# A change to a kernel

A Trainium2 kernel in raw Bass. Each change is traced through the code before it is run; then its result is given, and at the end why.

## The inputs

From the reference program:

~~~python
kernel_name = 'mk_vit_tower_d2_tok_img768_r4_d709d2'
~~~

The reference program's inputs, by name, type and shape:

~~~text
x: float32 [64, 3, 64, 64]
L0_tok_gamma: float32 [3840]
L0_tok_beta: float32 [3840]
L0_tok_W: float32 [3840, 192]
L0_tok_b: float32 [192]
L0_attn_qkv_w: float32 [576, 192]
L0_attn_qkv_b: float32 [576]
L0_attn_out_w: float32 [192, 192]
L0_attn_out_b: float32 [192]
L0_ffn_router_w: float32 [192, 8]
L0_ffn_router_b: float32 [8]
L0_ffn_w1: float32 [8, 192, 288]
L0_ffn_b1: float32 [8, 288]
L0_ffn_w2: float32 [8, 288, 192]
L0_ffn_b2: float32 [8, 192]
L1_attn_ln1_w: float32 [192]
L1_attn_ln1_b: float32 [192]
L1_attn_ln2_w: float32 [192]
L1_attn_ln2_b: float32 [192]
L1_attn_decay: float32 [192]
L1_attn_first: float32 [192]
L1_attn_Wk_a: float32 [192, 192]
L1_attn_Wv_a: float32 [192, 192]
L1_attn_Wr_a: float32 [192, 192]
L1_attn_Wo_a: float32 [192, 192]
L1_attn_Wk_f: float32 [768, 192]
L1_attn_Wv_f: float32 [192, 768]
L1_attn_Wr_f: float32 [192, 192]
L1_ffn_Wg: float32 [8, 192]
L1_ffn_bg: float32 [8]
L1_ffn_Wqkv: float32 [576, 192]
L1_ffn_bqkv: float32 [576]
L1_ffn_Wproj: float32 [192, 192]
L1_ffn_bproj: float32 [192]
L1_ffn_A: float32 [8, 16, 192]
L1_ffn_ba: float32 [8, 16]
L1_ffn_Bm: float32 [8, 576, 16]
L1_ffn_bb: float32 [8, 576]
~~~

## The kernel

This version passes the check below. Parts that the changes do not touch are left out, as marked.

~~~python
from contextlib import ExitStack
import numpy as np
from concourse import mybir
F32 = mybir.dt.float32
F16 = mybir.dt.float16
ALU = mybir.AluOpType
ACT = mybir.ActivationFunctionType
AX = mybir.AxisListType.X
P = 128
C = 192
CB = C - P
SEQ = 16
NT = 8
TOK = NT * P
HALF = TOK // 2
# ... lines 16 to 19 left out
E = 8
HID = 288
NCH = E * HID // P
# ... lines 23 to 26 left out
WS = 16.0
# ... lines 28 to 30 left out
K_ID = 0
# ... lines 32 to 36 left out
K_N = K_TRI + E * E
C_QB0, C_B1, C_LN1WA, C_LN1WB, C_LN1BA, C_LN1BB, C_LN2WA, C_LN2WB, C_LN2BA, C_LN2BB, C_DECA, C_DECB, \
    C_FIRA, C_FIRB, C_BA, C_QB1 = 0, 5, 23, 24, 25, 26, 27, 28, 29, 30, 31, 32, 33, 34, 35, 36
C_N = 41
# ... lines 41 to 45 left out
    LATE[_name] = _at
    _at += _width
LATE_N = _at
EARLY = {"qkv0": 0, "out0": 3 * C, "router": 4 * C}
EARLY_N = 4 * C + E
FULL_N = 6 * C + 3 * C + 3 * C
# ... lines 52 to 66 stand in the diff
        self.latest, self.count, self.total = {}, {}, 0
    def add(self, name, bank=None, by=None, at=None, counted=True):
        if bank is None:
            bank = self.total % 8
        self.bank[name] = bank
        self.before[name] = self.latest.get(bank)
        self.latest[bank] = name
        by = by or f"bank_free{bank}"
        self.count[by] = at or self.count.get(by, 0) + 1
        self.release[name] = (by, self.count[by])
        if counted:
            self.total += 1
            self.done[name] = self.total
def plan_fills():
# ... lines 81 to 85 left out
        for pr in pairs:
# ... lines 87 to 100 left out
    def attention(a):
        for step, hf in ATTENTION_ORDER:
# ... lines 103 to 115 left out
            elif step in ("values0", "values1"):
                for g in range(4):
                    f.add(("va", a, hf, int(step[-1]), g), by="v_dve_ready" if g % 2 == 0 else "v_act_ready")
                f.add(("vb", a, hf, int(step[-1])), by="v_act_ready")
            else:
                for i in range(4 if step in ("st", "ot") else 2):
                    f.add((step, a, hf, i), by={"st": "st_ready", "pt": "pt_ready", "ot": "os_ready"}.get(step))
    attention(0)
    for u in range(UNITS + 1):
        if u < UNITS:
            for n, _, _ in unit_chunks(u):
                f.add(("h", n), bank=n % 4, by="gelu_ready")
            if u == 0:
# ... lines 129 to 134 stand in the diff
            if u == 2:
                for hf in range(2):
                    f.add(("ct", hf), bank=4 + hf, by="ct_ready")
# ... lines 138 to 146 stand in the diff
    kvr(("k", 0), ("v", 0))
    norm("mix1", (2, 3))
    kvr(("k", 1))
    for b in range(3):
        for i in range(2):
            f.add(("gap", b, i), by="gap_read")
        if b == 0:
            kvr(("k", 2))
        for i in range(3):
            f.add(("over", b, i), by="ew_ready")
# ... lines 157 to 162 left out
    for pr in range(4):
# ... lines 164 to 169 left out
    for pr in range(2):
# ... lines 171 to 173 left out
    for pr in range(2):
        f.add(("kv", 0, pr))
    for pr in range(2):
        f.add(("r", 1, pr), by="tanh_ready")
    for pr in range(2):
# ... lines 179 to 190 left out
def build(nc, tok_x, tok_w, tok_wh, tok_g, tok_bt, tok_b, early, moe1, moe2, moe_b2, late, full, cols, rows, consts,
          out):
    f = plan_fills()
    with ExitStack() as ctx:
        def sb(name, shape, dt=F32):
            return ctx.enter_context(nc.sbuf_tensor(name, shape, dt))
        def sem(name):
            return ctx.enter_context(nc.semaphore(name))
        H = sb("H", [P, NT, C])
        K = sb("K", [P, K_N])
        col = sb("col", [P, C_N])
# ... lines 202 to 226 left out
        b2s = sb("b2s", [E, C])
        T_WORDS = 6144
        T = sb("T", [P, T_WORDS])
        BW = HALF + 1
        RW = 3 * BW
        R = sb("R", [P, 14 * RW])
        Q = sb("Q", [P, 6144])
        PS = ctx.enter_context(nc.psum_tensor("PS", [P, 8, 512], F32))
        def bank(name):
            return PS[:, f.bank[name], :]
        Z = T[:, 0:NT * C].rearrange("p (t n) -> p t n", t=NT)
# ... lines 238 to 255 left out
        m1a = R[:, 16384:16384 + M1].bitcast(F16).rearrange("p (l n) -> p l n", l=2)
        m1b = R[:, 16384 + M1:16384 + 2 * M1].bitcast(F16).rearrange("p (l n) -> p l n", l=2)
        m2 = sb("m2", [P, 2, NCH * C], F16)
# ... lines 259 to 266 left out
        O_hi = Q[:, 5376:5888].bitcast(F16).rearrange("p (t k n) -> p t k n", t=4, k=2)
        O_lo = Q[:, 5888:6144].bitcast(F16).rearrange("p (t n) -> p t n", t=4)
        smx = sb("smx", [P, 2, 3, 2 * NH])
        ranks = [v.rearrange("p (l t e f) -> p l t e f", l=2, t=NT, e=E) for v in (Q[:, 5120:6144], R[:, 20480:21504])]
        ge = [Q[:, 512 * i:512 * i + 512] for i in range(3)]
# ... lines 272 to 277 stand in the diff
        sy_bl = Q[:, 1280:1536].bitcast(F16)
        sy_hi = (sy_ah[:, 0:HALF], sy_bh, sy_ah[:, HALF:TOK])
        sy_lo = (sy_al[:, 0:HALF], sy_bl, sy_al[:, HALF:TOK])
        kfr = [Q[:, 1536 + 512 * i:2048 + 512 * i] for i in range(2)]
        kfs = [R[:, 512 * i:512 + 512 * i] for i in range(2)]
        kfh = Q[:, 3072:4608].bitcast(F16).rearrange("p (m n) -> p m n", m=6)
        kfl = Q[:, 4608:6144].bitcast(F16).rearrange("p (m n) -> p m n", m=6)
        kfh = (kfh, R[:, 8192:9728].bitcast(F16).rearrange("p (m n) -> p m n", m=6))
        kfl = (kfl, R[:, 9728:11264].bitcast(F16).rearrange("p (m n) -> p m n", m=6))
        tr_ = R[:, 2048:2048 + 4 * 2 * C].rearrange("p (r n) -> p r n", r=4)
# ... lines 288 to 301 left out
        loaded = {n: sem("in_" + n) for n in ("consts", "cols", "tokg", "early", "moe", "late", "full", "b2")}
# ... lines 303 to 307 left out
        psum_filled = sem("psum_filled")
        bank_free = [sem(f"bank_free{i}") for i in range(8)]
# ... lines 310 to 326 left out
        wlo = sem("wlo")
# ... lines 328 to 335 left out
        p_ready = sem("p_ready")
        pt_ready = sem("pt_ready")
        os_ready = sem("os_ready")
        ot_ready = sem("ot_ready")
        gate_ready = sem("gate_ready")
# ... lines 341 to 346 stand in the diff
        prod_ready = sem("prod_ready")
        re_ready = sem("re_ready")
        M_ready = sem("M_ready")
        ev_ready = sem("ev_ready")
        ew_ready = sem("ew_ready")
# ... lines 352 to 357 left out
        sq_ready = sem("sq_ready")
        kf_ready = sem("kf_ready")
        tanh_ready = sem("tanh_ready")
        ce_ready = sem("ce_ready")
        hw_ready = sem("hw_ready")
# ... lines 363 to 369 stand in the diff
        moe_pieces = []
        for a in range(0, M1, 576):
            moe_pieces.append((raw_m1a[:, a:a + 576], m1a[:, 0, a:a + 576], m1a[:, 1, a:a + 576], WS))
        for a in range(0, M1, 576):
            moe_pieces.append((raw_m1b[:, a:a + 576], m1b[:, 0, a:a + 576], m1b[:, 1, a:a + 576], WS))
# ... lines 375 to 383 stand in the diff
            late_pieces.append((raw_lb[:, a:b], late_b[:, 0, a:b], late_b[:, 1, a:b], WS))
        FW = 6 * C
        for a, b, s in ((0, 576, WS), (576, FW, WS), (FW, FW + 576, 1.0), (FW + 576, FULL_N, WS)):
            late_pieces.append((raw_f[:, a:b], fullp[:, 0, a:b], fullp[:, 1, a:b], s))
        NM, NL, N1 = len(moe_pieces), len(late_pieces), 2 * M1 // 576
        @block.sync
        def _(sp):
            sp.dma_start(K[:], consts).then_inc(loaded["consts"], 16)
            sp.dma_start(gbt[:, 0:32], tok_g).then_inc(loaded["tokg"], 16)
            sp.dma_start(gbt[:, 32:64], tok_bt).then_inc(loaded["tokg"], 16)
            sp.dma_start(tok_in[0], tok_x[0]).then_inc(x_in[0], 16)
            for k in (3, 0, 4, 1):
                sp.dma_start(raw_w[:, k], tok_w[:, k]).then_inc(tokw_in[k], 16)
            sp.dma_start(tok_in[1], tok_x[1]).then_inc(x_in[1], 16)
            for k in (5, 2):
                sp.dma_start(raw_w[:, k], tok_w[:, k]).then_inc(tokw_in[k], 16)
            sp.dma_start(raw_wh, tok_wh).then_inc(tokw_in[6], 16)
            sp.dma_start(tokb[:], tok_b).then_inc(loaded["cols"], 16)
            sp.dma_start(col[:], cols).then_inc(loaded["cols"], 16)
            sp.dma_start(rowr[:], rows).then_inc(loaded["cols"], 16)
            sp.dma_start(tok_in[2], tok_x[2]).then_inc(x_in[2], 16)
            sp.dma_start(raw_early, early).then_inc(loaded["early"], 16)
            sp.dma_start(b2s[:], moe_b2).then_inc(loaded["b2"], 16)
            for t in range(3, NT):
                sp.wait_ge(tokn_ready, t - 2)
                sp.dma_start(tok_in[t % 3], tok_x[t]).then_inc(x_in[t % 3], 16)
            sp.wait_ge(tokw_ready, 1)
            sp.wait_ge(act_step, 2)
            sp.wait_ge(folded, 3)
            sp.wait_ge(bank_free[f.bank["beta"]], f.release["beta"][1])
# ... lines 414 to 422 stand in the diff
                sp.dma_start(out[:, 2 * pr:2 * pr + 2, :], H[:, 2 * pr:2 * pr + 2, :]).then_inc(out_done, 16)
            sp.wait_ge(out_done, 4 * 16)
        @block.gpsimd
        def _(pool):
            nc.gpsimd.memset(mhalf[:], -0.5)
# ... lines 428 to 432 left out
            def one_over_std(n, t, w=1):
                pool.wait_ge(var_ready, n + 1)
                nc.gpsimd.tensor_scalar(ve[:, t:t + w], mv[:, t:t + w, 1], EPS, None, ALU.add).then_inc(pool_step, 1)
                steps[0] += 1
                pool.wait_ge(pool_step, steps[0])
                nc.gpsimd.tensor_tensor(rstd[:, t:t + w], ve[:, t:t + w], mhalf[:, 0:w], ALU.pow).then_inc(rstd_ready, 1)
            def low_part(n, raw, hi, lo):
                pool.wait_ge(whi, n + 1)
                nc.gpsimd.tensor_tensor(lo, raw, hi, ALU.subtract).then_inc(wlo, 1)
# ... lines 442 to 470 left out
            for t in range(4, NT):
                one_over_std(n, t)
                n += 1
            for i, (raw, hi, lo, _) in enumerate(moe_pieces):
                if i == 11:
                    for t in (0, 2):
                        one_over_std(n, t, 2)
                        n += 1
                low_part(i, raw, hi, lo)
            for t in (4, 6):
                one_over_std(n, t, 2)
# ... lines 482 to 496 stand in the diff
                                        ALU.mult).then_inc(ev_ready, 1)
            def denominator(b):
                pool.wait_ge(ew_ready, 3 * b + 3)
                pool.wait_ge(state_ready, b + 1)
                ef, eb = start(Mf, b), start(Mb, b, 1)
# ... lines 502 to 515 left out
        def _(act):
            hn = [0]
            def filled(name):
                act.wait_ge(psum_filled, f.done[name])
            def x_high(phase, pairs_=range(4)):
                for pr in pairs_:
                    name = ("x", phase, pr)
                    filled(name)
                    nc.scalar.activation(X_hi[:, 2 * pr:2 * pr + 2],
                                         bank(name).rearrange("p (t k n) -> p t k n", t=2, k=2),
                                         ACT.Copy).then_inc(hi_ready, 1)
                    hn[0] += 1
            def tok_norm(t):
                act.wait_ge(nbias_ready, t + 1)
                x, n, s_, b = tok_in[t % 3], tx_n[t % 2], rstd[:, t:t + 1], nbias[:, t % 2:t % 2 + 1]
                nc.scalar.activation(n[:, 0:FEAT], x, ACT.Identity, scale=s_, bias=b).then_inc(tokn_ready, 1)
            act.wait_ge(loaded["tokg"], 32)
# ... lines 533 to 542 left out
            nc.scalar.activation(wf[:, 6], raw_wh[:, 0], ACT.Copy, scale=gbt[:, 30:31]).then_inc(act_step, 1)
            nc.scalar.activation(wf[:, 7], raw_wh[:, 1], ACT.Copy, scale=gbt[:, 31:32]).then_inc(act_step, 1)
            tok_norm(1)
            for t in range(NT):
                for i in range(2):
# ... lines 548 to 551 left out
                    nc.scalar.activation(tx_f[t % 2][:, 4 * i:4 * i + 4, :], bank(name), ACT.Copy).then_inc(
# ... lines 553 to 555 left out
                if t == 0:
                    act.wait_ge(loaded["cols"], 48)
                    nc.scalar.activation(col16[:], col[:], ACT.Copy, scale=WS).then_inc(cols_ready, 1)
                    act.wait_ge(loaded["consts"], 16)
                    nc.scalar.activation(id16[:], K[:, K_ID:K_ID + P], ACT.Copy).then_inc(cols_ready, 1)
                    act.wait_ge(const_ready, 1)
                    for a, b, s_ in ((R_OUT, C, WS * WS), (R_RT, E, WS), (R_PJ, C, WS * WS), (R_GT, E, WS)):
                        nc.scalar.activation(row2[0:1, a:a + b], rowr[:, a:a + b], ACT.Copy,
                                             scale=s_).then_inc(cols_ready, 1)
                if t in (1, 2):
                    act.wait_ge(loaded["early"], 16)
                    w = (early_a, early_b)[t - 1]
                    nc.scalar.activation(w[:, 0, :], raw_early[:, t - 1], ACT.Copy, scale=WS).then_inc(wearly, 1)
                if t in (4, 6):
                    x_high("attn0", (t // 2 - 2,))
            def high_part(raw, hi, lo, scale):
                nc.scalar.activation(hi, raw, ACT.Copy, scale=scale).then_inc(act_step, 1)
                ast[0] += 1
                nc.scalar.activation(raw, raw, ACT.Copy, scale=scale).then_inc(whi, 1)
            ast = [2]
            def x_high_affine(phase, pairs_):
                for pr in pairs_:
                    act.wait_ge(xf_ready, xf[0] + 1)
                    xf[0] += 1
                    nc.scalar.activation(X_hi[:, 2 * pr:2 * pr + 2], xt_f[phase][:, pr], ACT.Copy).then_inc(hi_ready, 1)
                    hn[0] += 1
            xf = [0]
            def attention(a, before, spare=lambda step: None):
                cb = C_QB0 if a == 0 else C_QB1
                def values(hf, hl):
                    for g in (1, 3):
                        name = ("va", a, hf, hl, g)
                        filled(name)
                        nc.scalar.activation(VA[:, hl, 8 * g:8 * g + 8, :],
                                             bank(name).bitcast(F16).rearrange("p (s n) -> p s n", s=8),
                                             ACT.Copy).then_inc(v_act_ready, 1)
                    name = ("vb", a, hf, hl)
                    filled(name)
                    nc.scalar.activation(VB[:, hl], bank(name).bitcast(F16).rearrange("p (s n) -> p s n", s=16),
                                         ACT.Copy).then_inc(v_act_ready, 1)
                for step, hf in ATTENTION_ORDER:
                    if (step, hf) in before:
                        before[step, hf]()
                    if step == "qkv":
# ... lines 600 to 602 left out
                        for i, (s, o, m) in enumerate(SLOTS):
                            name = ("qkv", a, hf, s)
                            filled(name)
                            nc.scalar.activation(pairs[s][0:m, 0, :], bank(name)[0:m], ACT.Identity,
                                                 bias=col16[0:m, cb + i:cb + i + 1]).then_inc(hi_ready, 1)
# ... lines 608 to 614 left out
                    elif step == "pt":
                        for pr in range(2):
                            name = (step, a, hf, pr)
                            filled(name)
                            nc.scalar.activation(PT[:, 0, pr], bank(name)[:, 0:3 * P].rearrange("p (k n) -> p k n", k=3),
                                                 ACT.Copy).then_inc(hi_ready, 1)
                            hn[0] += 1
                    elif step == "ot":
                        for pr in range(2):
                            act.wait_ge(os_ready, 4 * (2 * a + hf) + 2 * pr + 2)
                            ts = slice(2 * pr, 2 * pr + 2)
                            nc.scalar.activation(O_hi[:, ts, 0], OS[:, ts, 0], ACT.Copy).then_inc(act_step, 1)
                            ast[0] += 1
                            nc.scalar.activation(O_hi[0:CB, ts, 1], OS[0:CB, ts, 1], ACT.Copy).then_inc(hi_ready, 1)
# ... lines 629 to 634 left out
            def moe_high(step):
                for _ in range(spare_pieces.get(step, 0)):
                    if mp[0] < NM:
                        if mp[0] in (0, N1):
                            act.wait_ge(loaded["moe"], 16 if mp[0] == 0 else 32)
# ... lines 640 to 642 left out
            lp = [0]
            def late_high():
                if lp[0] < NL:
                    if lp[0] == 0:
                        act.wait_ge(loaded["late"], 16)
                    if lp[0] == 2 * len(late_cuts):
                        act.wait_ge(loaded["full"], 16)
                    high_part(*late_pieces[lp[0]])
                    lp[0] += 1
            for u in range(UNITS):
                for n, c, slot in unit_chunks(u):
                    filled(("h", n))
                    if n >= 3:
                        act.wait_ge(hp_ready, n - 2)
                    b = col[:, C_B1 + c:C_B1 + c + 1]
                    nc.scalar.activation(ge[n % 3], bank(("h", n)), ACT.Gelu, bias=b,
                                         scale=1.0 / WS).then_inc(act_step, 1)
                    ast[0] += 1
                    if u >= 2:
                        filled(("y", u - 2, 1))
                    nc.scalar.activation(hgh[slot], bank(("h", n)), ACT.Gelu, bias=b,
                                         scale=1.0 / WS).then_inc(gelu_ready, 1)
                if u == 0:
                    x_high("moe", (2, 3))
                    act.wait_ge(gmax_ready, 1)
                    nc.scalar.activation(gat[:, 1], gat[:, 1], ACT.Exp).then_inc(exp_ready, 1)
                if u == 3:
                    for hf in range(2):
                        name = ("ct", hf)
# ... lines 672 to 684 stand in the diff
                    dst, fn, sc = {"k": (rK, ACT.Copy, 1 / WS), "v": (rV, ACT.Copy, 1 / WS),
                                   "r": (rT, ACT.Tanh, 0.5 / WS)}[n]
                    filled(name)
                    nc.scalar.activation(start(dst, block), bank(name), fn, scale=sc).then_inc(kvr_ready, 1)
            def decays(b):
                dec = C_DECB if b == 1 else C_DECA
                for i, (e1, e2) in enumerate(((start(E1f, b), start(E2f, b)), (start(E1b, b), start(E2b, b)))):
                    name = ("gap", b, i)
                    filled(name)
                    nc.scalar.activation(e2, bank(name), ACT.Relu, bias=col[:, dec:dec + 1]).then_inc(act_step, 1)
                    ast[0] += 1
                    nc.scalar.activation(e1, bank(name), ACT.Relu, bias=ndec[:, b % 2:b % 2 + 1],
                                         scale=-1.0).then_inc(gap_read, 1)
                    act.wait_ge(act_step, ast[0])
                    nc.scalar.activation(e2, e2, ACT.Exp, scale=-1.0).then_inc(re_ready, 1)
                    act.wait_ge(gap_read, 2 * b + i + 1)
                    nc.scalar.activation(e1, e1, ACT.Exp, scale=-1.0).then_inc(re_ready, 1)
            def weights(b):
                fir = C_FIRB if b == 1 else C_FIRA
                for i, e in enumerate((start(Mf, b), start(Mb, b, 1), start(rK, b))):
# ... lines 705 to 707 left out
                    nc.scalar.activation(e, bank(name), ACT.Exp, bias=u).then_inc(ew_ready, 1)
            def sy_high(b):
                act.wait_ge(sy_ready, 2 * b + 1)
                nc.scalar.activation(sy_hi[b], start(E1b, b), ACT.Copy).then_inc(hi_ready, 1)
# ... lines 712 to 726 left out
            def ffn_high(hf):
                for m in range(6):
# ... lines 729 to 732 left out
                    nc.scalar.activation(kfr[m % 2], bank(("kf", hf, m)), ACT.Relu, scale=1 / WS).then_inc(relu_ready, 1)
# ... lines 734 to 736 left out
            def receptance(hf):
                for pr in range(2):
                    name = ("r", hf, pr)
                    filled(name)
                    nc.scalar.activation(tr_[:, 2 * hf + pr], bank(name)[:, 0:2 * C], ACT.Tanh,
                                         scale=0.5 / WS).then_inc(tanh_ready, 1)
# ... lines 743 to 750 left out
            def gated(hf):
# ... lines 752 to 754 left out
                nc.scalar.activation(ceF[:, sl], bank(name), ACT.Copy).then_inc(ce_ready, 1)
                nc.scalar.activation(cstack[0:E, sl], bank(name)[0:E], ACT.Copy).then_inc(act_step, 1)
                nc.scalar.activation(cstack[64:64 + E, sl], bank(name)[0:E], ACT.Copy).then_inc(hi_ready, 1)
                ast[0] += 1
                act.wait_ge(hw_ready, 2 * hf + 1)
                nc.scalar.activation(hw_hi[:, sl], hwF, ACT.Copy).then_inc(hi_ready, 1)
# ... lines 761 to 767 left out
        def _(dve):
# ... lines 769 to 776 left out
            def filled(name):
                dve.wait_ge(psum_filled, f.done[name])
            def released(name):
                dve.wait_ge(bank_free[f.bank[name]], f.release[name][1])
# ... lines 781 to 785 left out
            dve.wait_ge(loaded["consts"], 16)
# ... lines 787 to 797 left out
            def tok_out(t):
                name = ("tok", t)
                filled(name)
                V.tensor_tensor(H[:, t], bank(name)[:, 0:C], tokb[:], ALU.add).then_inc(bank_free[f.bank[name]], 1)
                dve.wait_ge(bank_free[f.bank[name]], f.release[name][1])
            tok_stats(0)
            dve.wait_ge(loaded["tokg"], 32)
# ... lines 805 to 893 left out
            def attention(a, after_pair):
# ... lines 895 to 956 left out
                def outputs_low(hf):
# ... lines 958 to 963 left out
                    for pr in range(2):
# ... lines 965 to 967 left out
                        V.tensor_tensor(O_hi[64:P, sl, 1], OS[0:CB, sl, 1], O_hi[0:CB, sl, 1],
                                        ALU.subtract).then_inc(ot_ready, 1)
                def project(hf):
                    for pr in range(2):
# ... lines 972 to 974 left out
                        V.scalar_tensor_tensor(H[:, t:t + 2],
                                               bank(name)[:, 0:2 * C].rearrange("p (t n) -> p t n", t=2),
                                               1.0 / (WS * WS), H[:, t:t + 2], ALU.mult,
                                               ALU.add).then_inc(bank_free[f.bank[name]], 1)
# ... lines 979 to 1026 left out
            def gate_logits(name, tiles):
# ... lines 1028 to 1031 left out
                V.tensor_scalar(g[:, 0], lg, 1.0 / WS, None, ALU.mult).then_inc(bank_free[f.bank[name]], 1)
# ... lines 1033 to 1035 left out
                V.tensor_tensor(g[:, 1], g[:, 0], gsum[:, 0, tiles][:, :, None].broadcast_to(small),
                                ALU.subtract).then_inc(gmax_ready, 1)
# ... lines 1038 to 1060 left out
            for t in range(NT):
# ... lines 1062 to 1065 left out
                if t == 0:
                    filled("beta")
                    dve.wait_ge(loaded["cols"], 48)
                    V.tensor_tensor(tokb[:], tokb[:], bank("beta")[:, 0:C], ALU.add).then_inc(bank_free[f.bank["beta"]], 1)
                    released("beta")
                if t == 2:
                    dve.wait_ge(cols_ready, 6)
                    for a, b, s in ((R_OUT, C, WS * WS), (R_RT, E, WS), (R_PJ, C, WS * WS), (R_GT, E, WS)):
                        V.scalar_tensor_tensor(row2[32:33, a:a + b], rowr[:, a:a + b], s, row2[0:1, a:a + b], ALU.mult,
                                               ALU.subtract).then_inc(cols_ready, 1)
                if t in (4, 5):
                    w = (early_a, early_b)[t - 4]
                    dve.wait_ge(wearly, t - 3)
                    V.scalar_tensor_tensor(w[:, 1], raw_early[:, t - 4], WS, w[:, 0], ALU.mult,
                                           ALU.subtract).then_inc(early_low, 1)
# ... lines 1081 to 1083 left out
                if t >= 2:
                    ln_norm(t - 2, H, seen[t - 2], t - 2)
            tok_out(NT - 1)
            seen[NT - 1] = ln_stats(NT - 1, H)
            ln_norm(NT - 2, H, seen[NT - 2], NT - 2)
            x_low("attn0", (2,))
            ln_norm(NT - 1, H, seen[NT - 1], NT - 1)
            xc[0] = NT
            attention(0, lambda pr: None)
            norm_tiles(H, tiles=range(4, 8))
# ... lines 1094 to 1099 stand in the diff
                    x_affine_low("mix1", (0, 1))
                if u < UNITS:
                    for n, _, slot in unit_chunks(u):
                        dve.wait_ge(gelu_ready, n + 1)
                        V.tensor_tensor(hgl[slot], ge[n % 3], hgh[slot], ALU.subtract).then_inc(hp_ready, 1)
                if u == 1:
                    gates(slice(0, NT), False)
                    V.tensor_scalar(gat[:, 5], gat[:, 4], 1.0 / WS, None, ALU.mult).then_inc(gate_ready, 1)
                    dve.wait_ge(gate_ready, 1)
                if u:
                    hf, e = divmod(u - 1, E)
                    for pr in range(2):
                        name = ("y", u - 1, pr)
                        filled(name)
                        if e:
                            released(("y", u - 2, pr))
                        for j in range(2):
                            t = 4 * hf + 2 * pr + j
# ... lines 1118 to 1133 stand in the diff
                    V.tensor_scalar(ndec[:], col[:, C_DECA:C_DECB + 1], -1.0, None, ALU.mult)
                    V.tensor_scalar(negid[:], K[:, K_ID:K_ID + P], -1.0, None, ALU.mult)
                    for b in range(3):
                        w = start(rW0, b)
                        link(V.tensor_scalar(w, w, deca[b], None, ALU.add))
# ... lines 1139 to 1141 left out
                if u == UNITS - 1:
# ... lines 1143 to 1190 left out
            def outputs(b):
                dve.wait_ge(kvr_ready, KVR_ORDER.index(("r", b)) + 1)
                name = ("num", b)
                filled(name)
                V.scalar_tensor_tensor(start(Af, b), start(rT, b), 1.0, bank(name), ALU.add,
                                       ALU.mult).then_inc(bank_free[f.bank[name]], 1)
                released(name)
                name = ("den", b)
                filled(name)
                V.reciprocal(start(E2b, b), bank(name)).then_inc(bank_free[f.bank[name]], 1)
                released(name)
# ... lines 1202 to 1207 stand in the diff
                if t % 2 == 0:
                    name = ("wo", t // 2)
                    filled(name)
                    V.scalar_tensor_tensor(Z[:, t:t + 2], bank(name)[:, 0:2 * C].rearrange("p (t n) -> p t n", t=2),
                                           0.5 / WS, Z[:, t:t + 2], ALU.mult, ALU.add).then_inc(
                                               bank_free[f.bank[name]], 1)
                    released(name)
            norm_tiles(Z, wo_out, range(0, 4))
# ... lines 1216 to 1220 left out
            def ffn_low(hf):
                for m in range(6):
# ... lines 1223 to 1229 left out
                    V.tensor_tensor(kfl[hf][:, m], kfs[m % 2], kfh[hf][:, m], ALU.subtract).then_inc(kf_ready, 1)
            def ffn_out(hf):
                for pr in range(2):
# ... lines 1233 to 1236 left out
                    V.scalar_tensor_tensor(uu[:, pr], tr_[:, 2 * hf + pr], 1.0, bank(name)[:, 0:2 * C], ALU.add,
                                           ALU.mult).then_inc(bank_free[f.bank[name]], 1)
# ... lines 1239 to 1248 left out
            def gates_by_rank(hf):
# ... lines 1250 to 1252 left out
                V.tensor_copy(crep1[:, tiles].rearrange("p t (r e) -> p t r e", e=E),
                              gat[:, 5, tiles][:, :, None, :].broadcast_to([P, 4, 16, E])).then_inc(gate_ready, 1)
            def gated(hf):
# ... lines 1256 to 1258 left out
                V.tensor_tensor(cstack[32:32 + E, sl], bank(name)[0:E], cstack[0:E, sl],
                                ALU.subtract).then_inc(bank_free[f.bank[name]], 1)
# ... lines 1261 to 1268 left out
                V.tensor_tensor(hw_lo[:, sl], hwF, hw_hi[:, sl], ALU.subtract).then_inc(hw_ready, 1)
# ... lines 1270 to 1274 left out
        def _(pe):
            T_ = nc.tensor
            def free(name):
                if f.before[name]:
                    by, count = f.release[f.before[name]]
                    pe.wait_ge(readers[by], count)
            def mm(o, w, x, start, stop):
                return T_.matmul(o, w, x, start=start, stop=stop, skip_group_check=True)
            ident = K[:, K_ID:K_ID + P]
            pe.wait_ge(loaded["consts"], 16)
            pe.wait_ge(loaded["tokg"], 32)
# ... lines 1286 to 1294 left out
            def tok_turn(t):
                pe.wait_ge(tokn_ready, t + 1)
                for i in range(2):
# ... lines 1298 to 1302 left out
                    last.then_inc(psum_filled, 1)
            def tok_product(t):
# ... lines 1305 to 1314 left out
                last.then_inc(psum_filled, 1)
            xc = [0]
            def turn(phase, pairs_=range(4)):
                for pr in pairs_:
# ... lines 1319 to 1329 left out
                    last.then_inc(psum_filled, 1)
            def by_rows(o, wa, wb, col0, m, hf, more=()):
                xa, xb = X_hi[:, 4 * hf:4 * hf + 4, 0], X_hi[:, 4 * hf:4 * hf + 4, 1]
                xl = X_lo[:, 4 * hf:4 * hf + 4]
                s = slice(col0, col0 + m)
                mm(o, wa[:, 0, s], xa, True, False)
                mm(o, wa[:, 0, s], xl, False, False)
                mm(o, wa[:, 1, s], xa, False, False)
                mm(o, wb[:, 0, s], xb, False, False)
                for w, x in more:
                    mm(o, w, x, False, False)
                return mm(o, wb[:, 1, s], xb, False, True)
# ... lines 1342 to 1349 left out
            def attention(a, x_pairs, before):
# ... lines 1351 to 1369 left out
                def scores(hf):
# ... lines 1371 to 1375 left out
                    for pr in range(2):
# ... lines 1377 to 1400 left out
                        last.then_inc(psum_filled, 1)
                def values(hf, hl):
                    pe.wait_ge(bd_ready, 3 * (2 * a + hf) + 3)
                    for g in range(4):
# ... lines 1405 to 1409 left out
                        last.then_inc(psum_filled, 1)
# ... lines 1411 to 1418 left out
                    last.then_inc(psum_filled, 1)
                def turn_scores(hf):
                    for pr in range(2):
# ... lines 1422 to 1426 left out
                        last.then_inc(psum_filled, 1)
                def turn_probabilities(hf):
                    for pr in range(2):
# ... lines 1430 to 1435 left out
                        last.then_inc(psum_filled, 1)
                def outputs(hf):
# ... lines 1438 to 1441 left out
                    for pr in range(2):
# ... lines 1443 to 1455 left out
                        for s in range(8):
# ... lines 1457 to 1461 left out
                            for k, r in ((0, slice(0, CB)), (1, slice(CB, P))):
                                last = mm(ob[k][0:CB, 0, ol], VB[r, 1, i], PT[r, 0, pr, 2, ql], False, True)
                                if s == 7:
                                    last.then_inc(psum_filled, 1)
                def project(hf):
                    c1 = EARLY["out0"] if a == 0 else LATE["proj"]
                    for pr in range(2):
# ... lines 1469 to 1475 left out
                        last.then_inc(psum_filled, 1)
# ... lines 1477 to 1493 left out
            def router(name, tiles, wa, wb, at, bias):
# ... lines 1495 to 1498 left out
                last.then_inc(psum_filled, 1)
            beta((3, 0, 4))
            for t in range(NT + 1):
                if t < NT:
                    tok_turn(t)
                if t == 0:
                    beta((1, 5, 2, 6, 7)).then_inc(psum_filled, 1)
# ... lines 1506 to 1513 left out
            pe.wait_ge(wlo, N1)
            for u in range(UNITS + 1):
                if u < UNITS:
                    for n, c, _ in unit_chunks(u):
                        free(("h", n))
                        by_rows(bank(("h", n)), m1a, m1b, P * c, P, u // E).then_inc(psum_filled, 1)
                if u == 0:
# ... lines 1521 to 1548 stand in the diff
                            name = ("ct", hf)
                            free(name)
                            for i in range(4):
                                last = T_.transpose(bank(name)[0:E, P * i:P * i + P], gat[:, 4, 4 * hf + i], ident)
# ... lines 1553 to 1568 stand in the diff
                    c0 = LATE["kvr"] + C * "kvr".index(n)
                    free(name)
                    if block == 1:
                        for hf in range(2):
                            last = by_rows(bank(name)[64 * hf:64 * hf + 64], late_a, late_b, c0 + P, CB, hf)
                    else:
                        last = by_rows(bank(name), late_a, late_b, c0, P, block // 2)
                    last.then_inc(psum_filled, 1)
# ... lines 1577 to 1581 left out
            def added(name, *terms):
# ... lines 1583 to 1585 left out
                last.then_inc(psum_filled, 1)
# ... lines 1587 to 1599 left out
            kvr(("r", 0), ("r", 1), ("r", 2))
            for b in range(3):
                pe.wait_ge(prod_ready, b + 1)
                pe.wait_ge(num_ready, b + 1)
                added(("num", b), (ident, start(Af, b)), (ident, start(rV, b)), (ident, start(Ab, b, 1)))
# ... lines 1605 to 1610 stand in the diff
                pe.wait_ge(sy_ready, 4 + 2 * (pr // 2))
                for j in range(2):
                    t = 2 * pr + j
                    o = bank(name)[:, C * j:C * j + C]
                    x = slice(P * t, P * t + P)
                    mm(o, sy_ah[:, x], late_a[:, 0, c0], j == 0, False)
                    mm(o, sy_al[:, x], late_a[:, 0, c0], False, False)
                    mm(o, sy_ah[:, x], late_a[:, 1, c0], False, False)
# ... lines 1619 to 1626 left out
                last.then_inc(psum_filled, 1)
            def ffn_keys(hf):
                for m in range(6):
# ... lines 1630 to 1633 left out
                    by_rows(bank(name), late_a, late_b, LATE["kf"] + P * m, P, hf).then_inc(psum_filled, 1)
            def receptance(hf):
                for pr in range(2):
# ... lines 1637 to 1642 left out
                    last.then_inc(psum_filled, 1)
            def ffn_values(hf):
                for pr in range(2):
# ... lines 1646 to 1657 left out
                    last.then_inc(psum_filled, 1)
# ... lines 1659 to 1667 left out
            def gated(hf):
# ... lines 1669 to 1673 left out
                last.then_inc(psum_filled, 1)
                name = ("la", hf)
                free(name)
                by_rows(bank(name), late_a, late_b, LATE["la"], P, hf).then_inc(psum_filled, 1)
# ... lines 1678 to 1714 left out
def kernel(**inputs):
# ... lines 1716 to 1759 left out
    late = two([g["L1_attn_Wk_a"].T, g["L1_attn_Wv_a"].T, g["L1_attn_Wr_a"].T, g["L1_attn_Wo_a"].T, g["L1_attn_Wk_f"].T,
# ... lines 1761 to 1776 left out
    for name, a in (("tok_x", tok_x), ("tok_w", tok_w), ("tok_wh", tok_wh), ("tok_g", tok_g), ("tok_bt", tok_bt),
# ... lines 1778 to 1782 left out
        args.append(nc.dram_tensor(name, a.shape, F32, kind="ExternalInput").ap())
    args.append(nc.dram_tensor("out", (P, NT, C), F32, kind="ExternalOutput").ap())
# ... lines 1785 to 1787 left out
~~~

## The check

Each version is built for the chip and then run in the instruction-level simulator with its race detector on. The run must end, and the outputs must be finite and agree with the reference within bounds. A version can fail by a data race, a semaphore race, a deadlock, NaN or inf, wrong values, a read of memory that it has not written, or a refusal by the build. The simulator fills memory that was never written with NaN and refuses most reads of bytes that still belong to an earlier tile.

## Change 1, to the kernel above

~~~diff
--- before.py
+++ after.py
@@ -52,15 +52,8 @@
 SLOTS = (("QA", 0, P), ("KA", P, P), ("VA", 2 * P, P), ("KVB", 3 * P, P), ("QB", 4 * P, CB))
 UNITS = 2 * E
 def unit_chunks(u):
-    e = u % E
-    n = 2 * u + u // 4
-    chunks = []
-    if e % 4 == 0:
-        chunks.append((n, 2 * E + e // 4, 4 + u // 4 % 2))
-        n += 1
-    else:
-        n += 1
-    return chunks + [(n + i, 2 * e + i, (2 * u + i) % 4) for i in range(2)]
+    return [(2 * u + i, 2 * (u % E) + i, (2 * u + i) % 4) for i in range(2)]
+LEFT = {4: 0, 6: 1, 9: 2, 11: 3}
 class Fills:
     def __init__(self):
         self.bank, self.before, self.done, self.release = {}, {}, {}, {}
@@ -129,6 +122,9 @@
                 f.add(("x", "moe", 2), bank=4, by="x_ready", at=7)
                 f.add(("x", "moe", 3), bank=5, by="x_ready", at=8)
                 f.add("router0", bank=6)
+            if u in LEFT:
+                f.add(("hl", LEFT[u]), bank=5 + 2 * (u % 2), by="left_gelu")
+                f.add(("g", LEFT[u]), bank=4 + 2 * (u % 2))
         if u:
             for pr in range(2):
                 f.add(("y", u - 1, pr), bank=4 + 2 * ((u - 1) % 2) + pr)
@@ -138,9 +134,9 @@
             if u == UNITS - 1:
                 for pr in range(2):
                     f.add(("x", "mix1", pr), bank=pr, by="xf_ready")
-            if u % E == 0:
+            if u - 2 in LEFT:
                 for pr in range(2):
-                    f.add(("b2", 2 * (u // E - 1) + pr), bank=4 + 2 * (u % 2) + pr)
+                    f.add(("z", LEFT[u - 2], pr), bank=4 + 2 * (u % 2) + pr)
     def kvr(*names):
         for name in names:
             f.add(name, by="kvr_ready")
@@ -272,6 +268,10 @@
         hgh = [Q[:, 1536 + 512 * i:1792 + 512 * i].bitcast(F16) for i in range(6)]
         hgl = [Q[:, 1792 + 512 * i:2048 + 512 * i].bitcast(F16) for i in range(6)]
         ctT = Q[0:E, 4608:5632]
+        sel = T[0:E, 4608:4864].rearrange("p (a n) -> p a n", a=2)
+        glf = [R[:, 512 * i:512 * i + 512] for i in range(2)]
+        glh = [R[:, 1024 + 256 * i:1280 + 256 * i].bitcast(F16) for i in range(2)]
+        gll = [R[:, 1536 + 256 * i:1792 + 256 * i].bitcast(F16) for i in range(2)]
         sy_ah = Q[:, 0:512].bitcast(F16)
         sy_al = Q[:, 512:1024].bitcast(F16)
         sy_bh = Q[:, 1024:1280].bitcast(F16)
@@ -341,6 +341,10 @@
         ct_ready = sem("ct_ready")
         gelu_ready = sem("gelu_ready")
         hp_ready = sem("hp_ready")
+        left_gelu = sem("left_gelu")
+        left_high = sem("left_high")
+        left_low = sem("left_low")
+        sel_ready = sem("sel_ready")
         kvr_ready = sem("kvr_ready")
         mx_ready = sem("mx_ready")
         gap_read = sem("gap_read")
@@ -363,7 +367,7 @@
         h_ready = sem("h_ready")
         readers = {"tokx_ready": tokx_ready, "x_ready": x_ready, "xf_ready": xf_ready, "qkv_ready": qkv_ready,
                    "st_ready": st_ready, "v_dve_ready": v_dve_ready, "v_act_ready": v_act_ready, "pt_ready": pt_ready,
-                   "os_ready": os_ready, "ct_ready": ct_ready, "gelu_ready": gelu_ready,
+                   "os_ready": os_ready, "ct_ready": ct_ready, "gelu_ready": gelu_ready, "left_gelu": left_gelu,
                    "kvr_ready": kvr_ready, "gap_read": gap_read, "ew_ready": ew_ready, "relu_ready": relu_ready, "tanh_ready": tanh_ready, "hw_ready": hw_ready}
         readers.update({f"bank_free{i}": bank_free[i] for i in range(8)})
         block = ctx.enter_context(nc.Block())
@@ -375,9 +379,10 @@
         for a in range(0, NCH * C, 576):
             moe_pieces.append((raw_m2[:, a:a + 576], m2[:, 0, a:a + 576], m2[:, 1, a:a + 576], WS))
         late_pieces = []
-        raw_la = T[:, 0:LATE_N]
-        raw_lb = T[:, LATE_N:2 * LATE_N]
-        raw_f = T[:, 0:FULL_N]
+        RAW = 8208
+        raw_la = R[:, RAW:RAW + LATE_N]
+        raw_lb = R[:, RAW + LATE_N:RAW + 2 * LATE_N]
+        raw_f = R[:, RAW + 2 * LATE_N:RAW + 2 * LATE_N + FULL_N]
         late_cuts = [(a, min(a + 576, LATE_N)) for a in range(0, LATE_N, 576)]
         for a, b in late_cuts:
             late_pieces.append((raw_la[:, a:b], late_a[:, 0, a:b], late_a[:, 1, a:b], WS))
@@ -414,9 +419,8 @@
             sp.dma_start(T[:, 0:2 * M1], moe1).then_inc(loaded["moe"], 16)
             sp.wait_ge(wlo, N1)
             sp.dma_start(raw_m2, moe2).then_inc(loaded["moe"], 16)
-            sp.wait_ge(wlo, NM)
-            sp.dma_start(T[:, 0:2 * LATE_N], late).then_inc(loaded["late"], 16)
-            sp.wait_ge(wlo, NM + 2 * len(late_cuts))
+            sp.wait_ge(psum_filled, f.done["ot", 0, 1, 3])
+            sp.dma_start(R[:, RAW:RAW + 2 * LATE_N], late).then_inc(loaded["late"], 16)
             sp.dma_start(raw_f, full).then_inc(loaded["full"], 16)
             for pr in range(4):
                 sp.wait_ge(h_ready, pr + 1)
@@ -482,15 +486,18 @@
                 n += 1
             for i, (raw, hi, lo, _) in enumerate(late_pieces):
                 low_part(NM + i, raw, hi, lo)
+                if 7 <= i < 11:
+                    t = 2 * (i % 2 == 0)
+                    one_over_std(n, t, 2)
+                    n += 1
             pool.wait_ge(wlo, NM + NL)
             nc.gpsimd.tensor_copy(fullp[64:64 + E, 0, FW + 576:FULL_N],
                                   fullp[64:64 + E, 1, FW + 576:FULL_N]).then_inc(wlo, 1)
             pool.wait_ge(wlo, NM + NL + 1)
-            for hf in range(2):
-                for _ in ("H", "Z"):
-                    for t in (4 * hf, 4 * hf + 2):
-                        one_over_std(n, t, 2)
-                        n += 1
+            for _ in ("H", "Z"):
+                for t in (4, 6):
+                    one_over_std(n, t, 2)
+                    n += 1
             def weighted(b):
                 pool.wait_ge(re_ready, 4 * b + 4)
                 nc.gpsimd.tensor_tensor(EV[:, HALF * b:HALF * b + HALF], start(E2b, b), start(rV, b),
@@ -672,13 +679,24 @@
                         filled(name)
                         nc.scalar.activation(ctT[:, HALF * hf:HALF * (hf + 1)], bank(name)[0:E],
                                              ACT.Copy).then_inc(ct_ready, 1)
+                if u in LEFT:
+                    n = LEFT[u]
+                    filled(("hl", n))
+                    if n >= 2:
+                        act.wait_ge(left_low, n - 1)
+                    c = C_B1 + 2 * E + n % 2
+                    nc.scalar.activation(glf[n % 2], bank(("hl", n)), ACT.Gelu, bias=col[:, c:c + 1],
+                                         scale=1.0 / WS).then_inc(left_gelu, 1)
+                if u - 1 in LEFT:
+                    n = LEFT[u - 1]
+                    act.wait_ge(bank_free[f.bank["g", n]], f.release["g", n][1])
+                    if n >= 2:
+                        filled(("z", n - 2, 1))
+                    nc.scalar.activation(glh[n % 2], glf[n % 2], ACT.Copy).then_inc(left_high, 1)
                 if u > 1:
-                    late_high()
                     late_high()
                 if u == UNITS - 1:
                     x_high_affine("mix1", (0, 1))
-            while lp[0] < NL:
-                late_high()
             def kvr(*names):
                 for name in names:
                     n, block = name
@@ -1094,6 +1112,8 @@
             x_low("moe", (2, 3))
             dve.wait_ge(loaded["b2"], 16)
             link(V.tensor_scalar(b2s[:], b2s[:], WS, None, ALU.mult))
+            V.tensor_copy(sel.rearrange("p a (k r) -> p (a k) r", r=32),
+                          K[0:E, K_ID:K_ID + E][:, :, None].broadcast_to([E, E, 32])).then_inc(sel_ready, 1)
             gate_logits("router0", slice(0, NT))
             for u in range(UNITS + 1):
                 if u == UNITS:
@@ -1118,16 +1138,30 @@
                             ins = V.scalar_tensor_tensor(H[:, t], bank(name)[:, C * j:C * j + C], gat[:, 5, t, e:e + 1],
                                                          H[:, t], ALU.mult, ALU.add)
                         ins.then_inc(bank_free[f.bank[name]], 1)
-                    if e == E - 1:
+                    if u - 2 in LEFT:
+                        n = LEFT[u - 2]
                         for pr in range(2):
-                            name = ("b2", 2 * hf + pr)
+                            name = ("z", n, pr)
                             filled(name)
-                            released(("y", u - 1, pr))
-                            t = 4 * hf + 2 * pr
+                            if n // 2 == hf:
+                                released(("y", u - 1, pr))
+                            t = 4 * (n // 2) + 2 * pr
                             V.scalar_tensor_tensor(H[:, t:t + 2],
                                                    bank(name)[:, 0:2 * C].rearrange("p (t n) -> p t n", t=2), 1.0 / WS,
                                                    H[:, t:t + 2], ALU.mult, ALU.add).then_inc(bank_free[f.bank[name]], 1)
                             released(name)
+                if u in LEFT:
+                    n = LEFT[u]
+                    filled(("g", n))
+                    dve.wait_ge(left_gelu, n + 1)
+                    V.tensor_tensor(glf[n % 2], glf[n % 2], bank(("g", n)), ALU.mult).then_inc(
+                        bank_free[f.bank["g", n]], 1)
+                if u - 1 in LEFT:
+                    n = LEFT[u - 1]
+                    dve.wait_ge(left_high, n + 1)
+                    if n >= 2:
+                        filled(("z", n - 2, 1))
+                    V.tensor_tensor(gll[n % 2], glf[n % 2], glh[n % 2], ALU.subtract).then_inc(left_low, 1)
                 if u == E:
                     link(V.tensor_scalar(col[:, C_DECA:C_FIRB + 1], col[:, C_DECA:C_FIRB + 1], 1.0 / SEQ, None, ALU.mult))
                     link(V.memset(rW0[:], 0.0))
@@ -1202,6 +1236,7 @@
                 V.tensor_tensor(start(E1b, b), start(Af, b), start(E2b, b), ALU.mult).then_inc(sy_ready, 1)
                 next_high()
                 V.tensor_tensor(sy_lo[b], start(E1b, b), sy_hi[b], ALU.subtract).then_inc(sy_ready, 1)
+            dve.wait_ge(wlo, NM + NL + 1)
             for step, b in RECURRENCE_ORDER:
                 {"maxima": maxima, "states": states, "sums": sums, "outputs": outputs}[step](b)
             def wo_out(t):
@@ -1521,28 +1556,51 @@
                     turn("moe", (2, 3))
                     pe.wait_ge(x_ready, 8)
                     router("router0", range(NT), early_a, early_b, EARLY["router"], R_RT)
+                if u in LEFT:
+                    n = LEFT[u]
+                    name = ("hl", n)
+                    free(name)
+                    by_rows(bank(name), m1a, m1b, P * (2 * E + n % 2), P, n // 2).then_inc(psum_filled, 1)
+                    name = ("g", n)
+                    free(name)
+                    pe.wait_ge(ct_ready, 2)
+                    pe.wait_ge(sel_ready, 1)
+                    mm(bank(name), sel[:, n % 2], ctT[:, HALF * (n // 2):HALF * (n // 2 + 1)], True,
+                       True).then_inc(psum_filled, 1)
                 if u:
                     v = u - 1
-                    q = v // 4
-                    r = slice(32 * (v % 4), 32 * (v % 4) + 32)
-                    terms = [(r, 4 + q % 2, 2 * E + q % 2)] + [(slice(0, P), s_, c) for n, c, s_ in unit_chunks(v)[-2:]]
-                    pe.wait_ge(hp_ready, unit_chunks(v)[-1][0] + 1)
+                    pe.wait_ge(hp_ready, 2 * v + 2)
                     if v == 0:
                         pe.wait_ge(wlo, NM)
-                    free(("y", v, 0))
-                    free(("y", v, 1))
-                    for part in (terms[0:1], terms[1:3]):
+                    for pr in range(2):
+                        free(("y", v, pr))
+                        for j in range(2):
+                            o = bank(("y", v, pr))[:, C * j:C * j + C]
+                            x = slice(P * (2 * pr + j), P * (2 * pr + j) + P)
+                            for n, c, slot in unit_chunks(v):
+                                w = slice(C * c, C * c + C)
+                                mm(o, hgh[slot][:, x], m2[:, 0, w], j == 0 and n % 2 == 0, False)
+                                mm(o, hgl[slot][:, x], m2[:, 0, w], False, False)
+                                last = mm(o, hgh[slot][:, x], m2[:, 1, w], False, n % 2 == 1)
+                        last.then_inc(psum_filled, 1)
+                    if u - 2 in LEFT:
+                        n = LEFT[u - 2]
+                        pe.wait_ge(left_low, n + 1)
+                        w = slice(C * (2 * E + n % 2), C * (2 * E + n % 2) + C)
                         for pr in range(2):
+                            name = ("z", n, pr)
+                            free(name)
                             for j in range(2):
-                                o = bank(("y", v, pr))[:, C * j:C * j + C]
-                                x = slice(P * (2 * pr + j), P * (2 * pr + j) + P)
-                                for rows_, slot, c in part:
-                                    w = slice(C * c, C * c + C)
-                                    mm(o, hgh[slot][rows_, x], m2[rows_, 0, w], c >= 2 * E and j == 0, False)
-                                    mm(o, hgl[slot][rows_, x], m2[rows_, 0, w], False, False)
-                                    last = mm(o, hgh[slot][rows_, x], m2[rows_, 1, w], False, c == terms[2][2])
-                            if len(part) == 2:
-                                last.then_inc(psum_filled, 1)
+                                t = 2 * pr + j
+                                o = bank(name)[:, C * j:C * j + C]
+                                x = slice(P * t, P * t + P)
+                                mm(o, glh[n % 2][:, x], m2[:, 0, w], j == 0, False)
+                                mm(o, gll[n % 2][:, x], m2[:, 0, w], False, False)
+                                last = mm(o, glh[n % 2][:, x], m2[:, 1, w], False, n % 2 == 0)
+                            for j in range(2 * (n % 2)):
+                                t = 4 * (n // 2) + 2 * pr + j
+                                last = mm(bank(name)[:, C * j:C * j + C], ctT[:, P * t:P * t + P], b2s[:], False, True)
+                            last.then_inc(psum_filled, 1)
                     if u == 2:
                         pe.wait_ge(gate_ready, 1)
                         for hf in range(2):
@@ -1553,16 +1611,7 @@
                             last.then_inc(psum_filled, 1)
                     if u == UNITS - 1:
                         turn("mix1", (0, 1))
-                    if u % E == 0:
-                        pe.wait_ge(ct_ready, 2)
-                        for pr in range(2):
-                            name = ("b2", 2 * (u // E - 1) + pr)
-                            free(name)
-                            for j in range(2):
-                                t = 2 * name[1] + j
-                                last = mm(bank(name)[:, C * j:C * j + C], ctT[:, P * t:P * t + P], b2s[:], True, True)
-                            last.then_inc(psum_filled, 1)
-            pe.wait_ge(wlo, NM + NL + 1)
+            pe.wait_ge(wlo, NM + 2)
             def kvr(*names):
                 for name in names:
                     n, block = name
@@ -1605,6 +1654,7 @@
                 pe.wait_ge(den_ready, b + 1)
                 added(("den", b), (ident, start(Bf, b)), (ident, start(Bb, b, 1)), (ident, start(rK, b)))
             c0 = slice(LATE["wo"], LATE["wo"] + C)
+            pe.wait_ge(wlo, NM + NL + 1)
             for pr in range(4):
                 name = ("wo", pr)
                 free(name)
~~~

### Trace

1. Hunks in order.
- `unit_chunks`: two chunks per unit; `LEFT = {4: 0, 6: 1, 9: 2, 11: 3}` is new.
- `plan_fills`: fills `hl` (bank 5 + 2*(u%2), by `left_gelu`) and `g` (bank 4 + 2*(u%2)); `b2` goes, `z` comes (bank 4 + 2*(u%2) + pr).
- Buffers: `sel` in T 4608:4864; `glf`, `glh`, `gll` in R 0:2048.
- Semaphores: `left_gelu`, `left_high`, `left_low`, `sel_ready`; one `readers` entry.
- Raw late and full weights move from T to R at 8208; SP waits on `("ot", 0, 1, 3)` in place of `wlo`.
- Pool: four `one_over_std` calls move in among the late pieces.
- ACT: left-over gelu, `glh` copy, one `late_high` per unit, the tail `while` removed.
- DVE: `sel` copy, `z` adds in place of `b2`, the `g` product, `gll`, a `wlo` wait before the recurrence.
- PE: `hl`, `g`, rewritten `y`, `z`; `wlo` waits split.

2. Chunks. Unit 0 gives n = 0, 1; unit 7 gives 14, 15; unit 15 gives 30, 31, with c = 2e, 2e+1. `hp_ready` is raised once per n, so after unit v it is 2v + 2, which equals PE's `pe.wait_ge(hp_ready, 2 * v + 2)`. Slots (2u + i) % 4 repeat after two units, and ACT's `filled(("y", u - 2, 1))` covers that reuse. This closes.

3. Late weights. `late_pieces` appends the a cut and the b cut in one loop (both appends have the same indentation), so pieces 0 and 1 are columns 0:576 of both halves. `kvr` spans 3C = 576 columns, so `pe.wait_ge(wlo, NM + 2)` suffices if `kvr` stands first in `LATE`; that table is left out. One `late_high` for u = 2 to 15 makes 14 calls, enough for five cuts plus four full pieces, up to 2880 columns. `LATE_N` is left out too.

4. Placing of R. Raw late data starts at 8208 = 16 * 513. M1 is 18 * 128 = 2304, and `m1a` starts at 16384. The room between is 8176 words, of which `FULL_N` takes 2304. Whether `rW0`, cleared at u == E, or attention's buffers meet 8208 onwards or 0:2048 rests on lines left out. No verdict follows from them.

5. Pool. Pieces 7 to 10 bring t = 0, 2, 0, 2, the former order for H then Z. The DVE lines that raise `var_ready` for these are left out, so this ordering stays undecided.

6. Operands. `g` is a matmul with K = 8 from `sel[:, n % 2]` (8 rows, 128 columns) and `ctT` (8 rows, 512 columns): fp32, 512 outputs, one bank. `sel` is written by DVE before `sel_ready`, and PE waits for it; `ctT` is covered by `ct_ready` 2, written by ACT at u = 3. DVE's product takes `glf` from SBUF and one bank from PSUM; the Trainium skill's PSUM page allows VectorE at most one PSUM tensor input, so that is legal.

7. Fill order in the plan against PE. At one u: `h`, then `hl`, `g`, then `y`, then `z`. PE issues the same order. `ct` (u = 2) and `mix1` (u = 15) do not fall on a `z` unit (6, 8, 11, 13). The `psum_filled` numbers therefore match.

8. Banks, u = 4. `hl` 0 takes bank 5 and `g` 0 bank 4. `y` 3 takes 6 and 7. The former holder of 4 and 5 is `y` 2, released by DVE at u = 3. DVE does `y` 3, then the product for `g` 0, which raises `bank_free4`. At u = 5, `y` 4 takes 4 and 5 behind `g` 0 and `hl` 0. PE's `free` for bank 4 is met by the product and for bank 5 by `left_gelu` 1. At u = 5 ACT waits for `g` 0's release and copies `glh`; DVE then subtracts into `gll` and raises `left_low` to 1. Clean.

9. Banks, u = 6. Both tests are true: 6 is in `LEFT` (n = 1), and 6 - 2 = 4 is in `LEFT` (n = 0). The plan adds `hl` 1 on 5, `g` 1 on 4 + 2*(6%2) = 4, `y` 5 on 6 and 7, then `z` (0, 0) on 4 and `z` (0, 1) on 5. So `before[("z", 0, 0)]` is `("g", 1)`, and its release is the next count of `bank_free4`.

10. Can PE's `free(("z", 0, 0))` pass? It executes `pe.wait_ge(readers[by], count)` on `bank_free4` at `g` 1's count. The only instruction giving that increment is DVE's `V.tensor_tensor(glf[n % 2], glf[n % 2], bank(("g", n)), ALU.mult)` for n = 1, in DVE's block `if u in LEFT:` at u = 6. Earlier DVE increments on bank 4 belong to earlier fills, which have lower counts, so none can stand in for it.

11. Where is that product in DVE's stream? Under `if u:` comes the `y` loop, then `if u - 2 in LEFT:` with `filled(name)` for `("z", 0, 0)`, and only after it `if u in LEFT:`. DVE thus waits for `psum_filled` to reach `z` (0, 0)'s number before it issues the product for `g` 1.

12. Does anything else raise `psum_filled` that far? PE alone raises it, one per counted fill in program order, and PE stands at the wait of step 10 before the matmuls of `z` (0, 0). PE needs DVE's product, and DVE needs PE's fill. ACT cannot break it: `left_gelu` 2 frees only bank 5. The engines' streams run in program order here, so no schedule escapes.

13. The same pattern returns at u = 11: `g` 3 on bank 4 + 2 = 6 and `z` (2, 0) on bank 6. At u = 8 and 13 the unit is not in `LEFT`, and `z` follows fills already read.

14. Weighing. The unseen layout of R could hide a race, but nothing printed shows one. The cycle at u = 6 between PE's bank 4 wait and DVE's `filled(("z", 0, 0))` is certain on every schedule and precedes any output. The forecast is that the run stops with PE and DVE waiting on each other.

Verdict before the run: it deadlocks (chance of passing: 4 in 100).

### Result

The version deadlocked.

~~~text
DeadlockException: Deadlock detected!
simulate(): machine quiescent with 52 timeline(s) still parked — deadlock:
  core 0 I-1636: parked on SemWait { wait: SyncWait { sync_type: semaphore, id: 121, ant_name: Some("psum_filled"), wait_mode: sem_ge_imm, wait_value: Some(125), wait_reg: None }, receive_overhead_ns: 11 }
  core 0 I-272: parked on SemWait { wait: SyncWait { sync_type: semaphore, id: 146, ant_name: Some("whi"), wait_mode: sem_ge_imm, wait_value: Some(20), wait_reg: None }, receive_overhead_ns: 35 }
  core 0 I-4159: parked on SemWait { wait: SyncWait { sync_type: semaphore, id: 126, ant_name: Some("bank_free4"), wait_mode: sem_ge_imm, wait_value: Some(7), wait_reg: None }, receive_overhead_ns: 29 }
[cut]
~~~

## Trying a fix

Steps 9 to 12 found this fault. The parked `bank_free4` wait for 7 is likely PE's `free(("z", 0, 0))`, and `psum_filled` 125 likely DVE's `filled`. Pool's `whi` 20 follows from ACT's stall. DVE must issue the `g` product before the `z` adds; this also mends u = 11.

~~~diff
--- before.py
+++ after.py
@@ -1139,4 +1139,10 @@
                                                          H[:, t], ALU.mult, ALU.add)
                         ins.then_inc(bank_free[f.bank[name]], 1)
+                    if u in LEFT:
+                        n = LEFT[u]
+                        filled(("g", n))
+                        dve.wait_ge(left_gelu, n + 1)
+                        V.tensor_tensor(glf[n % 2], glf[n % 2], bank(("g", n)), ALU.mult).then_inc(
+                            bank_free[f.bank["g", n]], 1)
                     if u - 2 in LEFT:
                         n = LEFT[u - 2]
@@ -1151,10 +1157,4 @@
                                                    H[:, t:t + 2], ALU.mult, ALU.add).then_inc(bank_free[f.bank[name]], 1)
                             released(name)
-                if u in LEFT:
-                    n = LEFT[u]
-                    filled(("g", n))
-                    dve.wait_ge(left_gelu, n + 1)
-                    V.tensor_tensor(glf[n % 2], glf[n % 2], bank(("g", n)), ALU.mult).then_inc(
-                        bank_free[f.bank["g", n]], 1)
                 if u - 1 in LEFT:
                     n = LEFT[u - 1]
~~~

The product for `g` 1 now needs only `g` 1's fill and `left_gelu` 2, both available before `z` (0, 0). Its increment of `bank_free4` also comes before that of `z`, as in `plan_fills`. The same holds at u = 11 on bank 6. No count or space changes. The remaining risk is a fault hidden so far: the unseen layout of R and T, or Pool's reordered `one_over_std` calls. A pass is the likelier outcome. Chance of passing: 80 in 100.

The patched version failed with a data race.

~~~text
RaceCondition: Single-core race (core 0)
READ(H) without proper synchronization with prior op WRITE(H) which is DVE instruction #438, but this READ is only synchronized with DVE instructions through #433.
Prior Instruction I-1862 : DVE TensorScalarPtr wait:S[bank_free4]>=14 out=[dt.float32@H_set+768:[[1536, 128], [1, 192]]] in=[dt.float32@PS_set+3072:[[4096, 128], [1, 192]], dt.float32@gat_set+359:[[384, 128], [1, 1]], dt.float32@H_set+768:[[1536, 128], [1, 192]]] op0=AluOpType.mult reverse0=False op1=AluOpType.add reverse1=False apply_transpose=False is_tensor_scalar_addr=False is_scalar_tensor_tensor=True is_tensor_tensor_scan=False negate_second_output=False 
Current Instruction I-1868 : DVE BNStats out=[dt.float32@stats_set:[[60, 128], [1, 6]]] in=[dt.float32@H_set+768:[[1536, 128], [1, 192]]] 
~~~

### A second try, on top of the first

The deadlock is gone; its patch held, and a fault it hid now shows. The prior write I-1862 reads PSUM at 3072, bank 6, and `gat` at 359 = 5 * 64 + 4 * 8 + 7: `gat[:, 5, 4, 7]`. That is `y` (15, 0) at u = 16, adding into tile 4 of `H` (768 = 4 * 192). I-1868, `BNStats`, reads that tile with DVE ordered only through #433. The old `b2` block under `e == E - 1` waited with `released(("y", u - 1, pr))`; the change moved that wait into the `z` block, which runs at u = 6, 8, 11 and 13. Unit 8 keeps it, unit 16 loses it. The repair waits for both `y` releases after each half's last expert, before anything reads `H`.

~~~diff
--- before.py
+++ after.py
@@ -1139,4 +1139,7 @@
                                                          H[:, t], ALU.mult, ALU.add)
                         ins.then_inc(bank_free[f.bank[name]], 1)
+                    if e == E - 1:
+                        for pr in range(2):
+                            released(("y", u - 1, pr))
                     if u in LEFT:
                         n = LEFT[u]
~~~

At u = 16 DVE now waits for the releases of `y` (15, 0) and (15, 1) on banks 6 and 7, which its own adds raise, so no cycle can form. All four tiles of the second half are then complete before `BNStats`. At u = 8 the wait only repeats the one in the `z` block. What follows, the recurrence with late weights in R and the split `wlo` waits, has not been shown to run clean, so some doubt stays. Chance of passing: 84 in 100.

The patched version passed the check.

The pass confirms that both faults are gone and that the left-out layout of R and T and Pool's new order hold in the simulator; the patched version was not run on a chip. The patch cures both and keeps the whole change. The first edit only reorders two blocks of DVE. At u = 8 the added `released` waits and those in the `z` block are for the same counts, so one pair there is redundant but harmless. The printed lines show no other place to mend.

## Why change 1 failed

Two rules decide the case. For the deadlock: a bank's next fill waits for its last reader, and each engine's stream keeps its order, so the reader must take a bank's fills in the order of the plan. Before the change no `g` or `z` fills existed, and the `b2` fills followed `y` fills that DVE had already read.

For the data race: the Trainium skill's VectorE page says that program order on that engine does not make a read after a write safe; a semaphore wait between the two does. In its measurements one Vector instruction in between also removed the stale read. The `b2` block gave that order twice at u = 16: it waited for the last `y` adds, and then for its own adds, before the statistics read `H`. With the block gone, nothing did so for the second half.

On a chip (not run) the deadlock would stand as well: the skill's page on debugging hangs lists unsatisfiable semaphore waits as a cause. The missing wait leaves the read of `H` unordered, but no run shows a stale value there: DVE issues the adds for tiles 5, 6 and 7 between the write of tile 4 that the message names and its read.

The trace in hindsight. Steps 9 to 11 decided the deadlock, and their claims hold. Step 13's second cycle holds by the same arithmetic; the run stopped earlier, and the patched version lacks it.

The trace passed over the waits removed with the `b2` block. Step 1 lists the `z` adds as coming in place of `b2`, but `z` has no unit at u = 16, where the `b2` block had ordered the end of the second half. The second run showed that no left-out line covered it. Step 14's remark that nothing printed shows a race does not hold beyond the layout of R: the diff prints the loss of these waits, though the read of `H` after them is left out.

Steps 3, 4 and 5 rested on left-out lines. The pass of the patched version shows that these orders hold in the simulator, and settles nothing for a chip.

To carry over. When fills are interleaved on shared PSUM banks, check for each unit that the consumer's program order reads the earlier fill of a bank before it waits for the later one, above all where two schedule conditions such as `u in LEFT` and `u - 2 in LEFT` hold together. When a block is moved to other units, list the waits that it held and check that each unit which lost them, the last one above all, still has that order wherever a later access needs it.
